# A change to a kernel

A Trainium2 kernel in raw Bass. Each change is traced through the code before it is run; then its result is given, and at the end why.

## The inputs

The reference program's inputs, by name, type and shape:

~~~text
x: float32 [32, 64, 128]
ctx_768: float32 [32, 64, 96]
L0_xattn_Wq: float32 [128, 1024]
L0_xattn_Wk: float32 [96, 1024]
L0_xattn_Wv: float32 [96, 1024]
L0_xattn_Wo: float32 [1024, 128]
L0_xattn_bo: float32 [128]
L0_ffn_Wg: float32 [128, 16]
L0_ffn_bg: float32 [16]
L0_ffn_W1: float32 [16, 128, 512]
L0_ffn_b1: float32 [16, 512]
L0_ffn_W2: float32 [16, 512, 128]
L0_ffn_b2: float32 [16, 128]
L1_xattn_Wq: float32 [128, 128]
L1_xattn_Wk: float32 [128, 96]
L1_xattn_Wv: float32 [128, 96]
L1_xattn_Wo: float32 [128, 128]
L1_xattn_bo: float32 [128]
L1_ffn_Wqkv: float32 [6, 128, 3072]
L1_ffn_q_scale: float32 [6, 64]
L1_ffn_k_scale: float32 [6, 64]
L1_ffn_Wo: float32 [6, 1024, 128]
L1_ffn_ln_g: float32 [6, 128]
L1_ffn_ln_b: float32 [6, 128]
L1_ffn_W1: float32 [6, 128, 682]
L1_ffn_b1: float32 [6, 682]
L1_ffn_W2: float32 [6, 341, 128]
L1_ffn_b2: float32 [6, 128]
~~~

## The kernel

This version passes the check below. Parts that the changes do not touch are left out, as marked.

~~~python
from contextlib import ExitStack
import numpy as np
import concourse.bass as bass
from concourse import mybir
F32 = mybir.dt.float32
BF16 = mybir.dt.bfloat16
I32 = mybir.dt.int32
ALU = mybir.AluOpType
ACT = mybir.ActivationFunctionType
AX_X = mybir.AxisListType.X
P = 128
D = 128
BATCH, SEQ = 32, 64
TILES = BATCH * SEQ // P
CTX_D = 96
HEADS, HEAD_D = 16, 64
INNER = HEADS * HEAD_D
PAIRS = HEADS // 2
XHEADS, XHEAD_D = 4, 32
EXPERTS, HIDDEN = 16, 512
CAP = BATCH * SEQ // EXPERTS
SLOTS = EXPERTS * CAP
DEPTH = 6
WINDOW = 32
FF = D * 4 * 2 // 3
FF_CHUNKS = 3
# ... lines 27 to 31 left out
C_IDENT, C_SHIFT, C_TRI, C_ONES, C_MASK = 0, 128, 256, 384, 512
C_ROPE, C_EXPERT, C_END = 1024, 1280, 1296
B_MOE1, B_FF1, B_LNG, B_LNB, B_END = 0, 64, 100, 106, 112
# ... lines 35 to 38 left out
class Queue:
    def __init__(self, counts):
        self.steps, self.waited, self.counts = [], {}, counts
    def wait(self, *marks):
        for m in marks:
            if isinstance(m, (list, tuple)):
                self.wait(*m)
            elif m is not None and self.waited.get(m.sem, 0) < m.value:
                self.waited[m.sem] = m.value
                self.steps.append((None, m.sem, m.value))
    def do(self, instruction, sem=None, by=1):
        self.steps.append((instruction, sem, by))
        if sem is None:
            return None
        self.counts[sem] = self.counts.get(sem, 0) + by
        return Mark(sem, self.counts[sem])
# ... lines 55 to 62 left out
class Ring:
    def __init__(self, buffers):
        self.buffers, self.free, self.turn = buffers, [[] for _ in buffers], -1
    def take(self):
        self.turn = (self.turn + 1) % len(self.buffers)
        free, self.free[self.turn] = self.free[self.turn], None
        assert free is not None, "a buffer is taken before its last use is written down"
        return self.turn, self.buffers[self.turn], free
    def done(self, n, *marks):
        self.free[n] = list(marks)
def build(nc, t, out):
    counts = {}
    pe, act, dve, pool, sp = (Queue(counts) for _ in range(5))
    ctx = ExitStack()
    with ctx:
        def sb(name, shape, dt=F32):
            return ctx.enter_context(nc.sbuf_tensor(name, shape, dt))
        x = sb("x", [P, TILES, D])
        x_in = sb("x_in", [P, TILES, D])
        ctx_t = sb("ctx_t", [CTX_D, BATCH * SEQ])
        const = sb("const", [P, C_END])
        cols = sb("cols", [P, B_END])
        rows = sb("rows", [1, R_END])
        scales = sb("scales", [P, 2, DEPTH, HEAD_D])
        rope = sb("rope", [P, DEPTH, 4, HEAD_D])
        mask_b = sb("mask_b", [P, 512], BF16)
        ident_b = sb("ident_b", [P, P], BF16)
        tri_b = sb("tri_b", [P, P], BF16)
        ones_b = sb("ones_b", [P, P], BF16)
        w_in = [sb(f"w_in{n}", [P, 3 * INNER]) for n in range(2)]
        w_out = [sb(f"w_out{n}", [P, PAIRS, D]) for n in range(2)]
        w_ff1 = [sb(f"w_ff1{n}", [P, 2 * FF_CHUNKS, P]) for n in range(2)]
        w_ff2 = [sb(f"w_ff2{n}", [P, FF_CHUNKS, D]) for n in range(2)]
        wx = sb("wx", [P, 4, D])
# ... lines 97 to 103 stand in the diff
        r_sq = ring("sq", 2, [P, INNER])
        r_cos = ring("cos", 4, [P, INNER])
        r_sin = ring("sin", 2, [P, INNER])
        r_norm = ring("norm", 2, [P, 3, 2, HEADS])
        wide_rings = {
            "q": ring("qt", 1, [P, PAIRS, P]), "k": ring("kt", 1, [P, PAIRS, P]), "v": ring("v", 4, [P, INNER]),
            "p": ring("p", 2, [P, INNER]), "pt": ring("pt", 1, [P, INNER]), "ot": ring("ot", 1, [P, PAIRS, P])}
        narrow_rings = {
            "q": ring("xqt", 2, [P, 1, P]), "k": ring("xkt", 2, [P, 1, P]), "v": ring("xv", 3, [P, D]),
            "p": ring("xp", 2, [P, 2 * P]), "pt": ring("xpt", 1, [P, 2 * P]), "ot": ring("xot", 1, [P, 1, P])}
        rings_of = {"A": wide_rings, "L": wide_rings, "X": narrow_rings}
        r_soft = ring("soft", 5, [P, 3 * HEADS])
        r_ffx = ring("ffx", 1, [P, GROUP * P])
        r_gate = ring("gate", 2, [P, GROUP * P])
        r_hid = ring("hid", 1, [P, FF_CHUNKS, GROUP * P])
        r_big = Ring([ctx.enter_context(nc.psum_tensor(f"big{i}", [P, 1024], F32)) for i in range(3)])
        r_small = Ring([ctx.enter_context(nc.psum_tensor(f"small{i}", [P, 512], F32)) for i in range(2)])
        ident = const[:, C_IDENT:C_IDENT + P]
        shift = const[:, C_SHIFT:C_SHIFT + P]
        ones_row = const[0:1, C_ONES:C_ONES + P]
        m_const = sp.do(lambda e: e.dma_start(const[:, :], t["const"]), "const_loaded", 16)
        x_loaded = []
        x_d = t["x"].rearrange("(t p) d -> p t d", p=P)
        for q in range(4):
            a, b = 4 * q, 4 * q + 4
            x_loaded += 4 * [sp.do(lambda e, a=a, b=b: e.dma_start(x[:, a:b, :], x_d[:, a:b, :]),
                                   f"x_loaded{q}", 16)]
        for n, name in enumerate(("wq", "wk", "wv")):
            k = D if n == 0 else CTX_D
            m_wa = sp.do(lambda e, n=n, k=k, name=name: e.dma_start(
                w_in[1][0:k, n * INNER:(n + 1) * INNER], t[name]), "first_weights", 16)
        m_wa = sp.do(lambda e: e.dma_start(
            w_out[1][:, :, :], t["wo"].rearrange("(j p) n -> p j n", p=P)), "first_weights", 16)
        m_ctx = sp.do(lambda e: e.dma_start(ctx_t[:, :], t["ctx_t"]), "context_loaded", 16)
        for dst, src in ((cols[:, :], t["cols"]), (rows[:, :], t["rows"]), (wx[:, :, :], t["wx"]),
                         (wg[:, :], t["wg"]), (scales[:, :, :, :], t["scales"].to_broadcast([P, 2, DEPTH, HEAD_D]))):
            m_param = sp.do(lambda e, dst=dst, src=src: e.dma_start(dst, src), "parameters_loaded", 16)
        layer_free = [[], []]
        layer_loaded = {}
        def load_layer(n):
            b = n % 2
            sp.wait(layer_free[b])
            sem = f"layer_weights{b}"
            sp.do(lambda e: e.dma_start(w_in[b][:, :], t["wqkv"][n]), sem, 16)
            sp.do(lambda e: e.dma_start(w_out[b][:, :, :], t["lwo"][n].rearrange("(j p) n -> p j n", p=P)), sem, 16)
            sp.do(lambda e: e.dma_start(w_ff1[b][:, :, :], t["ff1"][n]), sem, 16)
            layer_loaded[n] = sp.do(lambda e: e.dma_start(
# ... lines 151 to 153 left out
        for dst, at, n in ((mask_b, C_MASK, 512), (ident_b, C_IDENT, P), (tri_b, C_TRI, P), (ones_b, C_ONES, P)):
            m_bf = dve.do(lambda e, dst=dst, at=at, n=n: e.tensor_copy(dst[:, :], const[:, at:at + n]), "bf16_constants")
        pool.wait(m_const, m_param)
        for n in range(DEPTH):
            for s in range(2):
                base = const[:, C_ROPE + 2 * s * HEAD_D:C_ROPE + 2 * (s + 1) * HEAD_D]
                m_rope = pool.do(lambda e, n=n, s=s, base=base: e.tensor_tensor(
                    rope[:, n, 2 * s, :], base[:, 0:HEAD_D], scales[:, s, n, :], ALU.mult), "rope_tables")
                half = HEAD_D // 2
                for h in range(2):
                    m_rope = pool.do(lambda e, n=n, s=s, base=base, h=h: e.tensor_tensor(
                        rope[:, n, 2 * s + 1, h * half:(h + 1) * half],
                        base[:, HEAD_D + h * half:HEAD_D + (h + 1) * half],
                        scales[:, s, n, (1 - h) * half:(2 - h) * half], ALU.mult), "rope_tables")
        x_ready = list(x_loaded)
        x_read = [[] for _ in range(TILES)]
        exp_tables = lambda: act.do(lambda e: e.preload_act_table_set("natural_log_exp_and_others"))
        exp_tables()
        def norm_factors(src, mark):
            sn, st, sfree = r_stat.take()
            dve.wait(mark, sfree)
            m = dve.do(lambda e: e.bn_stats(st[:, 0:6], src), "norm_stats")
            dve.wait(m)
            m = dve.do(lambda e: e.bn_aggr(st[:, 6:8], st[:, 0:6]), "norm_stats")
            act.wait(m)
            m = act.do(lambda e: e.activation(st[:, 8:9], st[:, 7:8], ACT.Ln, bias=st[:, 9:10]), "log")
            act.wait(m)
            m = act.do(lambda e: e.activation(st[:, 8:9], st[:, 8:9], ACT.Exp, scale=-0.5), "inverse_root")
            return sn, st, m
        def layer_norm(src, factors, place=None):
            sn, st, m = factors
            n, xn, free = r_xn.take() if place is None else (None, None, None)
            dve.wait(m, free)
            dst = xn[:, :] if place is None else place
            m = dve.do(lambda e: e.tensor_scalar(dst, src, st[:, 6:7], st[:, 8:9], ALU.subtract, ALU.mult),
                       "normalized")
            r_stat.done(sn, m)
            return n, xn, m
        for st in r_stat.buffers:
            m_eps = dve.do(lambda e, st=st: e.memset(st[:, 9:10], LN_EPS), "epsilon")
        act.wait(m_eps)
        floor_shift = sb("floor_shift", [P, 1])
        m_fs = dve.do(lambda e: e.memset(floor_shift[:, :], 0.5 * LN_SHIFT * float(np.log(2.0))), "epsilon")
        act.wait(m_fs)
        def transposed(src, mark):
            ps_n, ps, ps_free = r_small.take()
            pe.wait(mark, ps_free, m_const)
            m_read = pe.do(lambda e: e.transpose(ps[:, 0:P], src, ident), "tile_turned")
            n, xt, free = r_xt.take()
            act.wait(m_read, free)
            m = act.do(lambda e: e.activation(xt[:, :], ps[:, 0:P], ACT.Copy), "tile_copied")
            r_small.done(ps_n, m)
            return n, xt, m, m_read
        def evacuate(ps_n, ps, width, ring_to, mark, sem):
            n, dst, free = ring_to.take()
            flat = dst[:, :] if len(dst.shape) == 2 else dst[:, :, :].rearrange("p a b -> p (a b)")
            act.wait(mark, free)
# ... lines 211 to 219 stand in the diff
            i = s["tile"]
            ps_n, ps, ps_free = r_small.take()
            pe.wait(x_ready[i], ps_free)
            pe.do(lambda e: e.matmul(ps[0:64, 0:P], x[:, i, 0:64], ident, start=True, stop=True))
            m = pe.do(lambda e: e.matmul(ps[64:128, 0:P], x[:, i, 64:128], shift, start=True, stop=True),
                      "shifted")
            x_read[i] = [m]
            n, xt, free = r_xt.take()
            act.wait(m, free)
            m = act.do(lambda e: e.activation(xt[:, :], ps[:, 0:P], ACT.Copy), "tile_copied")
            r_small.done(ps_n, m)
            s["xt_n"], s["xt"], s["xt_m"] = n, xt, m
        def project_cross(s, which):
            i, first = s["tile"], s["kind"] == "A"
            n_out = PAIRS if first else 1
            ps_n, ps, free = r_big.take()
            pe.wait(free, s["xt_m"], m_ctx, m_wa if first else m_param)
            if which == "q":
                rhs, k = s["xt"][:, :], D
            else:
                rhs, k = ctx_t[:, i * P:(i + 1) * P], CTX_D
            off = 0 if which == "q" else INNER
            for j in range(n_out):
                lhs = w_in[1][0:k, off + j * P:off + (j + 1) * P] if first else wx[0:k, 0 if which == "q" else 1, :]
                m = pe.do(lambda e, j=j, lhs=lhs: e.matmul(ps[:, j * P:(j + 1) * P], lhs, rhs, start=True, stop=True),
                          "cross_projected" if j == n_out - 1 else None)
            if which == "q":
                r_xt.done(s["xt_n"], m)
            s[which + "_n"], s[which], s[which + "_m"] = evacuate(
                ps_n, ps, n_out * P, rings_of[s["kind"]][which], m, which + "_ready")
        def project_cross_v(s):
            i, first = s["tile"], s["kind"] == "A"
            ps_n, ps, free = r_big.take()
            pe.wait(free, m_ctx, m_wa if first else m_param)
            lhs = ctx_t[:, i * P:(i + 1) * P]
            if first:
# ... lines 256 to 259 left out
            else:
                m = pe.do(lambda e: e.matmul(ps[:, 0:D], lhs, wx[0:CTX_D, 2, :], start=True, stop=True), "v_projected")
            s["v_n"], s["v"], s["v_m"] = evacuate(ps_n, ps, INNER if first else D, rings_of[s["kind"]]["v"], m, "v_ready")
        def project_layer(s, which):
            b, col = s["layer"] % 2, {"q": 0, "k": 1, "v": 2}[which]
            ps_n, ps, free = r_big.take()
            pe.wait(free, s["xt_m"], layer_loaded[s["layer"]])
            for c in range(2):
                at = col * INNER + c * 512
                m = pe.do(lambda e, c=c, at=at: e.matmul(ps[:, c * 512:(c + 1) * 512], s["xt"][:, :],
                                                         w_in[b][:, at:at + 512], start=True, stop=True),
                          "rows_projected" if c else None)
            if which == "v":
                r_xt.done(s["xt_n"], m)
                s["v_n"], s["v"], s["v_m"] = evacuate(ps_n, ps, INNER, wide_rings["v"], m, "v_ready")
                return
            s[which + "_raw"] = evacuate(ps_n, ps, INNER, r_raw, m, "rows_raw")
        def rotate(s, which):
# ... lines 278 to 281 left out
            table = rope[:, s["layer"], 2 * col, None, :].to_broadcast([P, HEADS, HEAD_D])
            sine = rope[:, s["layer"], 2 * col + 1, :].rearrange("p (s d) -> p s d", s=2)[:, None, :, :].to_broadcast(
                [P, HEADS, 2, HEAD_D // 2])
            c_n, cs, c_free = r_cos.take()
            s_n, sn, s_free = r_sin.take()
            dve.wait(raw_m, c_free, s_free, m_rope)
            m_cos = dve.do(lambda e: e.tensor_tensor(heads(cs[:, :]), heads(raw[:, :]), table, ALU.mult), "rotated")
            m_sin = dve.do(lambda e: e.tensor_tensor(halves(sn[:, :]), halves(raw[:, :])[:, :, ::-1, :], sine, ALU.mult),
                           "rotated")
            pool.wait(m_sin)
            m_add = pool.do(lambda e: e.tensor_tensor(cs[:, :], cs[:, :], sn[:, :], ALU.add), "rotation_added")
            r_sin.done(s_n, m_add)
            s[which + "_raw"] = (raw_n, raw, raw_m, m_sin)
            s[which + "_rows"] = [c_n, cs, m_add]
        def square(s, which):
            raw_n, raw, raw_m, m_sin = s[which + "_raw"]
            sq_n, sq, sq_free = r_sq.take()
            act.wait(raw_m, sq_free)
            m = act.do(lambda e: e.activation(sq[:, :], raw[:, :], ACT.Square), "squared")
            r_raw.done(raw_n, m_sin, m)
            s[which + "_sq"] = (sq_n, sq, m)
        def sum_squares(s, which):
# ... lines 304 to 309 left out
            s["norm_m"] = dve.do(lambda e: e.tensor_reduce(
                nm[:, 0, col, :], sq[:, :].rearrange("p (h d) -> p h d", d=HEAD_D), AX_X, ALU.add), "norm_summed")
            r_sq.done(sq_n, s["norm_m"])
        def inverse_norms(s):
# ... lines 314 to 320 left out
            s["norm_m"] = act.do(lambda e: e.activation(nm[:, 2, :, :], nm[:, 1, :, :], ACT.Exp,
                                                        bias=floor_shift[:, :], scale=-0.5), "inverse_root")
        def scale_rows(s, which):
            c_n, cs, m_add = s[which + "_rows"]
            n_n, nm, _ = s["norm"]
# ... lines 326 to 334 left out
        def turn(s, which):
            c_n, cs, m_rows = s[which + "_rows"]
            ps_n, ps, free = r_big.take()
# ... lines 338 to 344 left out
        def scores(s):
# ... lines 346 to 351 left out
            ps_n, ps, free = r_big.take()
            pe.wait(free, s["q_m"], s["k_m"])
            qt, kt = s["q"], s["k"]
            if masked:
                pe.wait(m_bf)
# ... lines 357 to 390 left out
        def exponentials(s):
# ... lines 392 to 395 left out
        def normalize(s):
            p_n, p, t_n, sm, m, width, groups, _ = s["soft"]
# ... lines 398 to 409 left out
        def turn_probabilities(s):
            p_n, p, width = s["soft"][0], s["soft"][1], s["soft"][5]
            rings = rings_of[s["kind"]]
            ps_n, ps, free = r_big.take()
# ... lines 414 to 419 left out
        def weigh(s):
# ... lines 421 to 423 left out
            ps_n, ps, free = r_big.take()
            pe.wait(free, s["pt_m"], s["v_m"])
            for n in range(pairs):
                for h in range(2):
                    for b in range(2):
                        j = n
                        head = 2 * j + h
                        lo, at = (h * hd, b * 512 + j * SEQ) if wide else (head * hd, b * 512)
# ... lines 432 to 448 left out
        def output(s):
            i, kind = s["tile"], s["kind"]
            o = s["o"]
            ps_n, ps, free = r_small.take()
            pe.wait(free, s["o_m"], m_const, m_param)
            if kind != "L":
                at = R_BO0 if kind == "A" else R_BO1
# ... lines 456 to 463 left out
            dve.wait(m, x_read[i], x_ready[i])
            x_ready[i] = dve.do(lambda e: e.tensor_tensor(x[:, i, :], x[:, i, :], ps[:, 0:D], ALU.add), "x_updated")
            r_small.done(ps_n, x_ready[i])
            if kind == "X":
                pool.wait(x_ready[i])
                m_kept = pool.do(lambda e: e.tensor_copy(x_in[:, i, :], x[:, i, :]), "x_kept")
                dve.wait(m_kept)
                x_ready[i] = layer_norm(x[:, i, :], norm_factors(x[:, i, :], x_ready[i]), place=x[:, i, :])[2]
            s["done"] = m
        def ff_input(s):
            i = s["tile"]
            ps_n, ps, free = r_small.take()
            pe.wait(x_ready[i], free)
# ... lines 477 to 482 left out
            r_small.done(ps_n, m1)
            s["xs"] = (n, xs, norm_factors(xs[:, :], m2))
        def ff_norm(s):
            n, xs, factors = s["xs"]
            xn_n, xn, m = layer_norm(xs[:, :], factors)
            r_xs.done(n, m)
            s["xn"] = (xn_n, xn, m)
        def ff_turn(s):
            xn_n, xn, m = s["xn"]
            layer, g, k = s["layer"], s["group"], s["tile"] % GROUP
            ps_n, ps, free = r_small.take()
            pe.wait(m, free)
            m = pe.do(lambda e: e.transpose(ps[:, 0:P], xn[:, :], ident), "tile_turned")
            r_xn.done(xn_n, m)
            if k == 0:
                g["fx_n"], g["fx"], g["fx_free"] = r_ffx.take()
            act.wait(m, g["fx_free"], m_param)
            fx = g["fx"]
            g["fx_m"] = act.do(lambda e: e.activation(
                fx[:, k * P:(k + 1) * P], ps[:, 0:P], ACT.Identity, bias=cols[:, B_LNB + layer:B_LNB + layer + 1],
                scale=cols[:, B_LNG + layer:B_LNG + layer + 1]), "tile_copied")
            r_small.done(ps_n, g["fx_m"])
        def ff_hidden(s):
# ... lines 506 to 509 left out
            g["h_n"], hid, h_free = r_hid.take()
            g["h"] = hid
            for c in range(FF_CHUNKS):
                ps_n, ps, free = r_big.take()
# ... lines 514 to 518 left out
                at = B_FF1 + 2 * FF_CHUNKS * layer + c
                g_n, gate, g_free = r_gate.take()
                act.wait(m, g_free)
                m_g = act.do(lambda e, ps=ps, at=at, gate=gate: e.activation(
                    gate[:, :], ps[:, 0:512], ACT.Gelu,
                    bias=cols[:, at + FF_CHUNKS:at + FF_CHUNKS + 1]), "gated")
                dve.wait(m_g, h_free)
                g["h_m"] = dve.do(lambda e, ps=ps, at=at, gate=gate, c=c: e.scalar_tensor_tensor(
                    out=hid[:, c, :], in0=ps[:, 512:1024], scalar=cols[:, at:at + 1], in1=gate[:, :],
                    op0=ALU.add, op1=ALU.mult), "hidden_ready")
                r_gate.done(g_n, g["h_m"])
                r_big.done(ps_n, g["h_m"])
            exp_tables()
            r_ffx.done(g["fx_n"], m)
        def ff_output(s):
            layer, i, g = s["layer"], s["tile"], s["group"]
            k, hid = i % GROUP, g["h"]
            ps_n, ps, free = r_small.take()
            pe.wait(free, g["h_m"])
            at = R_FF2 + layer * D
            pe.do(lambda e: e.matmul(ps[:, 0:D], ones_row, rows[:, at:at + D], start=True, stop=False))
            for c in range(FF_CHUNKS):
                m = pe.do(lambda e, c=c: e.matmul(ps[:, 0:D], hid[:, c, k * P:(k + 1) * P], w_ff2[layer % 2][:, c, :],
                                                  start=False, stop=(c == FF_CHUNKS - 1)),
                          "ff_projected" if c == FF_CHUNKS - 1 else None)
            dve.wait(m, x_read[i])
            x_ready[i] = dve.do(lambda e: e.tensor_tensor(x[:, i, :], x[:, i, :], ps[:, 0:D], ALU.add), "x_updated")
            r_small.done(ps_n, x_ready[i])
            if k == GROUP - 1:
                r_hid.done(g["h_n"], m)
            if i == TILES - 1 and layer + 2 < DEPTH:
                layer_free[layer % 2] = [m]
                load_layer(layer + 2)
            if layer == DEPTH - 1:
                pool.wait(x_ready[i])
                m = pool.do(lambda e: e.tensor_tensor(x_in[:, i, :], x_in[:, i, :], x[:, i, :], ALU.add),
                            "result_ready")
                sp.wait(m)
# ... lines 557 to 568 stand in the diff
        answers = t["answers"]
        m_z = pool.do(lambda e: e.memset(zeros, 0.0), "zeros")
        sp.wait(m_z)
        d_v = dispatched.rearrange("(h p s) d -> h p (s d)", h=2, p=P)
        for h in range(2):
            m_clear = sp.do(lambda e, h=h: e.dma_start(d_v[h], zeros), "dispatch_cleared", 16)
        m_zero_row = sp.do(lambda e: e.dma_start(answers[SLOTS:SLOTS + 1, :], zeros_buf[0:1, 0, 0:D]), "zero_row", 16)
        r_hid.done(zeros_n, m_clear, m_zero_row)
        expert_w = {}
        def load_expert(e_id):
            n1, both, free1 = r_cos.take()
            n2, b2, free2 = r_b2.take()
            w1, w2 = both[:, 0:HIDDEN], both[:, HIDDEN:].rearrange("p (c d) -> p c d", d=D)
            sp.wait(free1, free2)
            sem = f"expert_weights{n1}"
            sp.do(lambda e: e.dma_start(w1, t["mw1"][e_id]), sem, 16)
            sp.do(lambda e: e.dma_start(b2[:, :], t["mb2"][e_id:e_id + 1, :]), sem, 16)
            m = sp.do(lambda e: e.dma_start(w2, t["mw2"][e_id].rearrange("(c p) d -> p c d", p=P)), sem, 16)
# ... lines 587 to 732 stand in the diff
                    if 0 <= step - lag < len(items):
                        stage(items[step - lag])
        project = lambda which: lambda s: (project_layer if s["kind"] == "L" else project_cross)(s, which)
        turn_of = lambda which: lambda s: turn(s, which)
# ... lines 737 to 801 stand in the diff
        sems = {name: ctx.enter_context(nc.semaphore(name)) for name in counts}
        block = ctx.enter_context(nc.Block())
        @block.sync
        def _(e):
            sp.play(e, sems)
        @block.scalar
        def _(e):
            act.play(e, sems)
        @block.gpsimd
        def _(e):
            pool.play(e, sems)
        @block.vector
        def _(e):
            dve.play(e, sems)
        @block.tensor
        def _(e):
            pe.play(e, sems)
def shape_constants():
    f = np.float32
    c = np.zeros((P, C_END), f)
    tok = np.arange(P)
    c[:, C_IDENT:C_IDENT + P] = np.eye(P)
    c[:, C_SHIFT:C_SHIFT + P] = (tok[:, None] + 1 == tok[None, :]) & (tok[None, :] % SEQ != 0)
    c[:, C_TRI:C_TRI + P] = tok[:, None] < tok[None, :]
# ... lines 826 to 839 left out
    c[:, C_EXPERT:C_EXPERT + EXPERTS] = np.arange(EXPERTS)
    return c
def kernel(**inputs):
# ... lines 843 to 846 left out
    ff1 = np.zeros((DEPTH, D, 2, FF_CHUNKS * P), np.float32)
    ff1[:, :, :, :FF] = v["L1_ffn_W1"].reshape(DEPTH, D, 2, FF)
    ffb = np.zeros((DEPTH, 2, FF_CHUNKS * P), np.float32)
    ffb[:, :, :FF] = v["L1_ffn_b1"].reshape(DEPTH, 2, FF)
    ff2 = np.zeros((DEPTH, FF_CHUNKS * P, D), np.float32)
    ff2[:, :FF] = v["L1_ffn_W2"]
    cols = np.concatenate([
        v["L0_ffn_b1"].reshape(EXPERTS * HIDDEN // P, P).T,
# ... lines 855 to 857 left out
    wx = np.zeros((P, 4, D), np.float32)
# ... lines 859 to 861 left out
    arrays = {
        "const": shape_constants(),
        "x": v["x"].reshape(-1, D),
        "ctx_t": np.ascontiguousarray(v["ctx_768"].reshape(-1, CTX_D).T),
        "wq": v["L0_xattn_Wq"], "wk": v["L0_xattn_Wk"], "wv": v["L0_xattn_Wv"], "wo": v["L0_xattn_Wo"],
        "cols": np.ascontiguousarray(cols), "rows": np.ascontiguousarray(rows), "wx": wx,
        "wg": v["L0_ffn_Wg"],
        "scales": np.stack([v["L1_ffn_q_scale"], v["L1_ffn_k_scale"]])[None],
        "wqkv": v["L1_ffn_Wqkv"], "lwo": v["L1_ffn_Wo"],
        "ff1": ff1.reshape(DEPTH, D, chunks, P), "ff2": ff2,
# ... lines 872 to 874 left out
    t = {name: nc.dram_tensor(name + "_dram", a.shape, mybir.dt.from_np(a.dtype), kind="ExternalInput").ap()
         for name, a in arrays.items()}
    t["dispatched"] = nc.dram_tensor("dispatched", [SLOTS, D], F32, kind="Internal").ap()
    t["answers"] = nc.dram_tensor("answers", [SLOTS + 1, D], F32, kind="Internal").ap()
    out = nc.dram_tensor("out_dram", [BATCH * SEQ, D], F32, kind="ExternalOutput").ap()
    build(nc, t, out)
    r = run_bass_kernel_spmd(nc, [{name + "_dram": a for name, a in arrays.items()}], core_ids=[0])
    return r.results[0]["out_dram"].reshape(BATCH, SEQ, D)
~~~

## The check

Each version is built for the chip and then run in the instruction-level simulator with its race detector on. The run must end, and the outputs must be finite and agree with the reference within bounds. A version can fail by a data race, a semaphore race, a deadlock, NaN or inf, wrong values, a read of memory that it has not written, or a refusal by the build. The simulator fills memory that was never written with NaN and refuses most reads of bytes that still belong to an earlier tile.

## Change 1, to the kernel above

~~~diff
--- before.py
+++ after.py
@@ -97,7 +97,7 @@
         wg = sb("wg", [D, EXPERTS])
         def ring(name, n, shape, dt=F32):
             return Ring([sb(f"{name}{i}", shape, dt) for i in range(n)])
-        r_stat = ring("stat", 4, [P, 12])
+        r_stat = ring("stat", 8, [P, 12])
         r_xn = ring("xn", 4, [P, D])
         r_xt = ring("xt", 5, [P, P])
         r_raw = ring("raw", 2, [P, INNER])
@@ -211,9 +211,11 @@
             m = act.do(lambda e: e.activation(flat[:, 0:width], ps[:, 0:width], ACT.Copy), sem)
             r_big.done(ps_n, m)
             return n, dst, m
-        def input_cross(s):
+        def input_factors(s):
             i = s["tile"]
-            n, xn, m = layer_norm(x[:, i, :], norm_factors(x[:, i, :], x_ready[i]))
+            s["factors"] = norm_factors(x[:, i, :], x_ready[i])
+        def input_turn(s):
+            n, xn, m = layer_norm(x[:, s["tile"], :], s["factors"])
             s["xt_n"], s["xt"], s["xt_m"], m_read = transposed(xn[:, :], m)
             r_xn.done(n, m_read)
         def input_layer(s):
@@ -557,12 +559,12 @@
                 s["stored"] = sp.do(lambda e: e.dma_start(out[i * P:(i + 1) * P, :], x_in[:, i, :]), "stored", 16)
         r_xs = ring("xs", 2, [P, D])
         logits = sb("logits", [P, TILES, EXPERTS])
-        onehot = sb("onehot", [P, TILES, EXPERTS])
+        work = ring("route_work", 2, [P, EXPERTS])
         onehot_b = sb("onehot_b", [P, TILES, EXPERTS], BF16)
+        chosen_b = sb("chosen_b", [P, TILES, EXPERTS], BF16)
         top = sb("top", [P, 8, TILES])
         slot = sb("slot", [P, 2, TILES], I32)
         r_b2 = ring("moe_b2", 4, [1, D])
-        r_row = ring("moe_row", 2, [P, D])
         zeros_n, zeros_buf, _ = r_hid.take()
         zeros = zeros_buf[:, 0:2, :].rearrange("p a b -> p (a b)")
         dispatched = t["dispatched"]
@@ -587,146 +589,168 @@
             expert_w[e_id] = (n1, w1, w2, n2, b2, m)
         for e_id in range(4):
             load_expert(e_id)
-        raw_logits = sb("raw_logits", [P, TILES, EXPERTS])
-        def route_norm(s):
+        def route_factors(s):
             i = s["tile"]
-            s["kept"] = layer_norm(x[:, i, :], norm_factors(x[:, i, :], x_ready[i]), place=x_in[:, i, :])[2]
+            s["factors"] = norm_factors(x[:, i, :], x_ready[i])
+        def route_turn(s):
+            i = s["tile"]
+            s["kept"] = layer_norm(x[:, i, :], s["factors"], place=x_in[:, i, :])[2]
+            s["rt_n"], s["rt"], s["rt_m"], _ = transposed(x_in[:, i, :], s["kept"])
         def route_logits(s):
             i = s["tile"]
-            xt_n, xt, m_t, _ = transposed(x_in[:, i, :], s["kept"])
             ps_n, ps, free = r_small.take()
-            pe.wait(m_t, free, m_param)
-            pe.do(lambda e: e.matmul(ps[:, 0:EXPERTS], xt[:, :], wg[:, :], start=True, stop=False))
+            pe.wait(s["rt_m"], free, m_param)
+            pe.do(lambda e: e.matmul(ps[:, 0:EXPERTS], s["rt"][:, :], wg[:, :], start=True, stop=False))
             m = pe.do(lambda e: e.matmul(ps[:, 0:EXPERTS], ones_row, rows[:, R_BG:R_BG + EXPERTS],
                                          start=False, stop=True), "logits_ready")
-            r_xt.done(xt_n, m)
+            r_xt.done(s["rt_n"], m)
             dve.wait(m)
-            s["logits"] = dve.do(lambda e: e.tensor_copy(raw_logits[:, i, :], ps[:, 0:EXPERTS]), "logits_copied")
+            s["logits"] = dve.do(lambda e: e.tensor_copy(logits[:, i, :], ps[:, 0:EXPERTS]), "logits_copied")
             r_small.done(ps_n, s["logits"])
-        def routed(tiles):
-            lgv = raw_logits[:, :, :]
-            m_l = [s["logits"] for s in tiles]
-            kept = [s["kept"] for s in tiles]
-            def chain(fn, *marks):
-                dve.wait(*marks)
-                m = dve.do(fn, "routing")
-                dve.wait(m)
-                return m
+        def chain(fn, *marks):
+            dve.wait(*marks)
+            m = dve.do(fn, "routing")
+            dve.wait(m)
+            return m
+        def route_choice(s):
+            i = s["tile"]
+            expert = const[:, C_EXPERT:C_EXPERT + EXPERTS]
+            w_n, w, w_free = work.take()
+            chain(lambda e: e.tensor_reduce(top[:, 0, i:i + 1], logits[:, i, :], AX_X, ALU.max), s["logits"], w_free)
+            chain(lambda e: e.tensor_scalar(w[:, :], logits[:, i, :], top[:, 0, i:i + 1], -64.0, ALU.is_ge, ALU.mult))
+            chain(lambda e: e.tensor_tensor(w[:, :], w[:, :], expert, ALU.add))
+            chain(lambda e: e.tensor_reduce(top[:, 3, i:i + 1], w[:, :], AX_X, ALU.min))
+            chain(lambda e: e.tensor_scalar(top[:, 3, i:i + 1], top[:, 3, i:i + 1], 64.0, None, ALU.add))
+            m = chain(lambda e: e.tensor_scalar(onehot_b[:, i, :], expert, top[:, 3, i:i + 1], None, ALU.is_equal))
+            s["choice"] = m
+            if i + 1 < TILES:
+                m = chain(lambda e: e.tensor_tensor(chosen_b[:, i + 1, :], chosen_b[:, i, :], onehot_b[:, i, :],
+                                                    ALU.add))
+            work.done(w_n, m)
+        def route_count(s):
+            i = s["tile"]
+            s["count_n"], ps, free = r_small.take()
+            s["count"] = ps
+            pe.wait(s["choice"], free, m_bf)
+            pe.do(lambda e: e.matmul(ps[:, 0:EXPERTS], tri_b[:, :], onehot_b[:, i, :], start=True, stop=False))
+            s["count_m"] = pe.do(lambda e: e.matmul(ps[:, 0:EXPERTS], ones_b[:, :], chosen_b[:, i, :],
+                                                    start=False, stop=True), "earlier_counted")
+        def route_slot(s):
+            i = s["tile"]
+            ps = s["count"]
+            w_n, w, w_free = work.take()
+            m = chain(lambda e: e.tensor_tensor(w[:, :], ps[:, 0:EXPERTS], onehot_b[:, i, :], ALU.mult),
+                      s["count_m"], w_free)
+            r_small.done(s["count_n"], m)
+            m = chain(lambda e: e.tensor_reduce(top[:, 4, i:i + 1], w[:, :], AX_X, ALU.add))
+            work.done(w_n, m)
+            chain(lambda e: e.tensor_scalar(top[:, 5, i:i + 1], top[:, 3, i:i + 1], float(CAP),
+                                            top[:, 4, i:i + 1], ALU.mult, ALU.add))
+            chain(lambda e: e.tensor_scalar(top[:, 6, i:i + 1], top[:, 4, i:i + 1], float(CAP), float(2 * SLOTS),
+                                            ALU.is_ge, ALU.mult))
+            chain(lambda e: e.tensor_tensor(top[:, 5, i:i + 1], top[:, 5, i:i + 1], top[:, 6, i:i + 1], ALU.add))
+            m = chain(lambda e: e.tensor_copy(slot[:, 0, i:i + 1], top[:, 5, i:i + 1]))
+            pool.wait(m, m_clear, s["kept"])
+            s["dispatched"] = pool.do(lambda e: e.indirect_dma_start(
+                out=dispatched, out_offset=bass.IndirectOffsetOnAxis(ap=slot[:, 0, i:i + 1], axis=0),
+                in_=x_in[:, i, :], in_offset=None, bounds_check=SLOTS - 1, oob_is_err=False), "dispatched", 16)
+            chain(lambda e: e.tensor_scalar(top[:, 7, i:i + 1], top[:, 5, i:i + 1], float(SLOTS), None, ALU.min))
+            s["slot"] = chain(lambda e: e.tensor_copy(slot[:, 1, i:i + 1], top[:, 7, i:i + 1]))
+        m_chosen = dve.do(lambda e: e.memset(chosen_b[:, 0, :], 0.0), "epsilon")
+        dve.wait(m_chosen)
+        def gates(tiles):
             whole = [P, TILES, EXPERTS]
-            spread = lambda n: top[:, n, :, None].to_broadcast(whole)
-            expert = const[:, C_EXPERT:C_EXPERT + EXPERTS]
-            experts = expert[:, None, :].to_broadcast(whole)
-            chain(lambda e: e.tensor_reduce(top[:, 0, :], lgv, AX_X, ALU.max), m_l)
-            m = chain(lambda e: e.tensor_tensor(logits[:, :, :], lgv, spread(0), ALU.subtract))
+            m = chain(lambda e: e.tensor_tensor(logits[:, :, :], logits[:, :, :],
+                                                top[:, 0, :, None].to_broadcast(whole), ALU.subtract))
             act.wait(m)
-            m_e = act.do(lambda e: e.activation(onehot[:, :, :], logits[:, :, :], ACT.Exp), "gate_exponentials")
-            chain(lambda e: e.tensor_reduce(top[:, 1, :], onehot[:, :, :], AX_X, ALU.add), m_e)
+            m = act.do(lambda e: e.activation(logits[:, :, :], logits[:, :, :], ACT.Exp), "gate_exponentials")
+            chain(lambda e: e.tensor_reduce(top[:, 1, :], logits[:, :, :], AX_X, ALU.add), m)
             chain(lambda e: e.reciprocal(top[:, 2, :], top[:, 1, :]))
-            chain(lambda e: e.tensor_scalar(logits[:, :, :], logits[:, :, :], 0.0, -64.0, ALU.is_ge, ALU.mult))
-            chain(lambda e: e.tensor_tensor(logits[:, :, :], logits[:, :, :], experts, ALU.add))
-            chain(lambda e: e.tensor_reduce(top[:, 3, :], logits[:, :, :], AX_X, ALU.min))
-            chain(lambda e: e.tensor_scalar(top[:, 3, :], top[:, 3, :], 64.0, None, ALU.add))
-            chain(lambda e: e.tensor_tensor(onehot[:, :, :], experts, spread(3), ALU.is_equal))
-            m = chain(lambda e: e.tensor_copy(onehot_b[:, :, :], onehot[:, :, :]))
+        QUARTER = EXPERTS // 4
+        tokens, replies = [], []
+        by_expert = lambda ap: ap.rearrange("(e p) d -> p e d", p=P)
+        def load_tokens(tiles):
+            sp.wait(tiles[-1]["dispatched"])
+            for h in range(2):
+                tokens.append(r_raw.take())
+                replies.append(r_sin.take())
+                for q in range(2):
+                    first = (2 * h + q) * QUARTER
+                    sp.wait(tokens[h][2])
+                    m = sp.do(lambda e, h=h, q=q, first=first: e.dma_start(
+                        tokens[h][1][:, q * QUARTER * D:(q + 1) * QUARTER * D].rearrange("p (e d) -> p e d", d=D),
+                        by_expert(dispatched[first * CAP:(first + QUARTER) * CAP, :])), f"tokens_loaded{2 * h + q}", 16)
+                    for s in experts[first:first + QUARTER]:
+                        s["tokens_m"] = m
+        def expert_turn(s):
+            h, k = divmod(s["expert"], EXPERTS // 2)
+            n, buf, _ = tokens[h]
+            s["xt_n"], s["xt"], s["xt_m"], m = transposed(buf[:, k * D:(k + 1) * D], s["tokens_m"])
+            if k == EXPERTS // 2 - 1:
+                r_raw.done(n, m)
+        def expert_hidden(s):
+            w1, xt = expert_w[s["expert"]][1], s["xt"]
+            ps_n, ps, free = r_big.take()
+            pe.wait(free, s["xt_m"], expert_w[s["expert"]][5])
+            for c in range(HIDDEN // P):
+                m = pe.do(lambda e, c=c: e.matmul(
+                    ps[:, c * P:(c + 1) * P], w1[:, c * P:(c + 1) * P], xt[:, :], start=True, stop=True),
+                    "expert_hidden" if c == HIDDEN // P - 1 else None)
+            r_xt.done(s["xt_n"], m)
+            s["h_n"], hb, h_free = r_sq.take()
+            s["h"] = hb
+            act.wait(m, h_free, m_param)
+            for c in range(HIDDEN // P):
+                at = B_MOE1 + s["expert"] * (HIDDEN // P) + c
+                m = act.do(lambda e, c=c, at=at: e.activation(
+                    hb[:, c * P:(c + 1) * P], ps[:, c * P:(c + 1) * P], ACT.Relu, bias=cols[:, at:at + 1]),
+                    "expert_relu")
+            r_big.done(ps_n, m)
+            s["h_m"] = m
+        def expert_output(s):
+            n1, _, w2, n2, b2, _ = expert_w[s["expert"]]
+            hb = s["h"]
             ps_n, ps, free = r_small.take()
-            pv = ps[:, 0:TILES * EXPERTS].rearrange("p (t e) -> p t e", e=EXPERTS)
-            pe.wait(m, free, m_bf)
-            pe.do(lambda e: e.matmul(pv, tri_b[:, :], onehot_b[:, :, :], start=True, stop=True))
-            for i in range(TILES - 1):
-                rest = TILES - 1 - i
-                m = pe.do(lambda e, i=i, rest=rest: e.matmul(
-                    pv[:, i + 1:, :], ones_b[:, :], onehot_b[:, i:i + 1, :].to_broadcast([P, rest, EXPERTS]),
-                    start=False, stop=True, skip_group_check=True), "earlier_counted" if rest == 1 else None)
-            chain(lambda e: e.tensor_tensor(logits[:, :, :], pv, onehot[:, :, :], ALU.mult), m)
-            m = chain(lambda e: e.tensor_reduce(top[:, 4, :], logits[:, :, :], AX_X, ALU.add))
+            pe.wait(free, s["h_m"])
+            pe.do(lambda e: e.matmul(ps[:, 0:D], ones_row, b2[:, :], start=True, stop=False))
+            for c in range(HIDDEN // P):
+                m = pe.do(lambda e, c=c: e.matmul(
+                    ps[:, 0:D], hb[:, c * P:(c + 1) * P], w2[:, c, :], start=False, stop=(c == HIDDEN // P - 1)),
+                    "expert_output" if c == HIDDEN // P - 1 else None)
+            r_b2.done(n2, m)
+            r_cos.done(n1, m)
+            r_sq.done(s["h_n"], m)
+            h, k = divmod(s["expert"], EXPERTS // 2)
+            n, y, y_free = replies[h]
+            dve.wait(m, y_free)
+            m = dve.do(lambda e: e.tensor_copy(y[:, k * D:(k + 1) * D], ps[:, 0:D]), "answer_copied")
             r_small.done(ps_n, m)
-            chain(lambda e: e.tensor_scalar(top[:, 5, :], top[:, 3, :], float(CAP), None, ALU.mult))
-            chain(lambda e: e.tensor_tensor(top[:, 5, :], top[:, 5, :], top[:, 4, :], ALU.add))
-            chain(lambda e: e.tensor_scalar(top[:, 6, :], top[:, 4, :], float(CAP), float(2 * SLOTS),
-                                            ALU.is_ge, ALU.mult))
-            chain(lambda e: e.tensor_tensor(top[:, 5, :], top[:, 5, :], top[:, 6, :], ALU.add))
-            chain(lambda e: e.tensor_copy(slot[:, 0, :], top[:, 5, :]))
-            chain(lambda e: e.tensor_scalar(top[:, 7, :], top[:, 5, :], float(SLOTS), None, ALU.min))
-            m = chain(lambda e: e.tensor_copy(slot[:, 1, :], top[:, 7, :]))
-            pool.wait(m, m_clear)
-            for i in range(TILES):
-                pool.wait(kept[i])
-                m_disp = pool.do(lambda e, i=i: e.indirect_dma_start(
-                    out=dispatched, out_offset=bass.IndirectOffsetOnAxis(ap=slot[:, 0, i:i + 1], axis=0),
-                    in_=x_in[:, i, :], in_offset=None, bounds_check=SLOTS - 1, oob_is_err=False), "dispatched", 16)
-            m_ans = []
-            sp.wait(m_disp)
-            rows_in = {}
-            def load_rows(e_id):
-                n, xr, free = r_row.take()
-                sp.wait(free)
-                rows_in[e_id] = (n, xr, sp.do(lambda e: e.dma_start(xr[:, :], dispatched[e_id * CAP:(e_id + 1) * CAP, :]),
-                                              f"slots_loaded{n}", 16))
-            load_rows(0)
-            for x_id in range(EXPERTS):
-                if x_id + 1 < EXPERTS:
-                    load_rows(x_id + 1)
-                n, xr, m = rows_in[x_id]
-                n1, w1, w2, n2, b2, m_w = expert_w[x_id]
-                xt_n, xt, m_t, m_read = transposed(xr[:, :], m)
-                r_row.done(n, m_read)
-                ps_n, ps, free = r_big.take()
-                pe.wait(free, m_t, m_w)
-                for c in range(HIDDEN // P):
-                    m = pe.do(lambda e, c=c, ps=ps, w1=w1, xt=xt: e.matmul(
-                        ps[:, c * P:(c + 1) * P], w1[:, c * P:(c + 1) * P], xt[:, :], start=True, stop=True),
-                        "expert_hidden" if c == HIDDEN // P - 1 else None)
-                r_xt.done(xt_n, m)
-                h_n, hb, h_free = r_sq.take()
-                act.wait(m, h_free)
-                for c in range(HIDDEN // P):
-                    at = B_MOE1 + x_id * (HIDDEN // P) + c
-                    m = act.do(lambda e, c=c, ps=ps, hb=hb, at=at: e.activation(
-                        hb[:, c * P:(c + 1) * P], ps[:, c * P:(c + 1) * P], ACT.Relu, bias=cols[:, at:at + 1]),
-                        "expert_relu")
-                r_big.done(ps_n, m)
-                ps_n, ps, free = r_small.take()
-                pe.wait(free, m)
-                pe.do(lambda e, ps=ps, b2=b2: e.matmul(ps[:, 0:D], ones_row, b2[:, :],
-                                                       start=True, stop=False))
-                for c in range(HIDDEN // P):
-                    m = pe.do(lambda e, c=c, ps=ps, hb=hb, w2=w2: e.matmul(
-                        ps[:, 0:D], hb[:, c * P:(c + 1) * P], w2[:, c, :], start=False, stop=(c == HIDDEN // P - 1)),
-                        "expert_output" if c == HIDDEN // P - 1 else None)
-                r_b2.done(n2, m)
-                r_cos.done(n1, m)
-                r_sq.done(h_n, m)
-                y_n, y, y_free = r_xn.take()
-                dve.wait(m, y_free)
-                m = dve.do(lambda e, y=y, ps=ps: e.tensor_copy(y[:, :], ps[:, 0:D]), "answer_copied")
-                r_small.done(ps_n, m)
+            if k % QUARTER == QUARTER - 1:
+                first, at = s["expert"] + 1 - QUARTER, (k + 1 - QUARTER) * D
                 act.wait(m)
-                m = act.do(lambda e, x_id=x_id, y=y: e.dma_start(answers[x_id * CAP:(x_id + 1) * CAP, :], y[:, :]),
-                           f"answer_stored{y_n}", 16)
-                r_xn.done(y_n, m)
-                m_ans.append(m)
-                if x_id + 4 < EXPERTS:
-                    load_expert(x_id + 4)
-            answered.extend(m_ans[-len(r_xn.buffers):])
+                m = act.do(lambda e: e.dma_start(
+                    by_expert(answers[first * CAP:(first + QUARTER) * CAP, :]),
+                    y[:, at:at + QUARTER * D].rearrange("p (e d) -> p e d", d=D)), "answers_stored", 16)
+                if k == EXPERTS // 2 - 1:
+                    r_sin.done(n, m)
+                answered.append(m)
+            if s["expert"] + 4 < EXPERTS:
+                load_expert(s["expert"] + 4)
         answered = []
-        def fetch_answer(s):
-            i = s["tile"]
-            n, y, free = r_back.take()
-            pool.wait(free, answered, m_zero_row)
-            m = pool.do(lambda e: e.indirect_dma_start(
-                out=y[:, :], out_offset=None, in_=answers,
-                in_offset=bass.IndirectOffsetOnAxis(ap=slot[:, 1, i:i + 1], axis=0),
-                bounds_check=SLOTS, oob_is_err=False), f"answer_fetched{n}", 16)
-            s["back"] = (n, y, m)
+        def fetch_answers(tiles):
+            pool.wait(tiles[-1]["dispatched"], tiles[-1]["slot"], answered, m_zero_row)
+            for s in tiles:
+                i = s["tile"]
+                s["back"] = pool.do(lambda e, i=i: e.indirect_dma_start(
+                    out=x_in[:, i, :], out_offset=None, in_=answers,
+                    in_offset=bass.IndirectOffsetOnAxis(ap=slot[:, 1, i:i + 1], axis=0),
+                    bounds_check=SLOTS, oob_is_err=False), f"answer_fetched{i % 4}", 16)
         def add_answer(s):
             i = s["tile"]
-            n, y, m = s["back"]
-            dve.wait(m)
+            dve.wait(s["back"])
             x_ready[i] = dve.do(lambda e: e.scalar_tensor_tensor(
-                out=x[:, i, :], in0=y[:, :], scalar=top[:, 2, i:i + 1], in1=x[:, i, :],
+                out=x[:, i, :], in0=x_in[:, i, :], scalar=top[:, 2, i:i + 1], in1=x[:, i, :],
                 op0=ALU.mult, op1=ALU.add), "x_updated")
-            r_back.done(n, x_ready[i])
-        r_back = ring("back", 4, [P, D])
         def run(stages):
             for step in range(max(len(items) + lag for _, items, lag in stages)):
                 for stage, items, lag in stages:
@@ -737,65 +761,78 @@
         first = [{"kind": "A", "tile": i} for i in range(TILES)]
         run([
             (scores, first, 2),
+            (route_logits, first, 5),
             (turn_probabilities, first, 3),
-            (input_cross, first, 0),
             (project("k"), first, 1),
+            (route_choice, first, 5),
             (exponentials, first, 2),
+            (input_factors, first, 0),
             (weigh, first, 3),
             (project("q"), first, 1),
             (normalize, first, 2),
-            (route_norm, first, 4),
+            (route_factors, first, 4),
+            (project_cross_v, first, 1),
+            (route_count, first, 5),
             (output, first, 3),
-            (project_cross_v, first, 1),
-            (route_logits, first, 4),
+            (route_slot, first, 5),
+            (input_turn, first, 0),
+            (route_turn, first, 4),
         ])
-        routed(first)
         layer_free[1] = [first[-1]["done"]]
+        experts = [{"expert": n} for n in range(EXPERTS)]
+        load_tokens(first)
+        gates(first)
+        run([
+            (expert_turn, experts, 0),
+            (expert_hidden, experts, 1),
+            (expert_output, experts, 2),
+        ])
+        fetch_answers(first)
         load_layer(1)
-        second = [{"kind": "X", "tile": i} for i in range(TILES)]
+        second = [{"kind": "X", "tile": i, "back": first[i]["back"]} for i in range(TILES)]
         groups = [[{} for _ in range(TILES // GROUP)] for _ in range(DEPTH)]
         layers = [{"kind": "L", "layer": n, "tile": i, "group": groups[n][i // GROUP]}
                   for n in range(DEPTH) for i in range(TILES)]
-        start = 8
+        start = 6
         of = lambda stage, which: lambda s: stage(s, which)
         run([
-            (fetch_answer, second, 0),
-            (add_answer, second, 2),
-            (input_cross, second, 3),
             (scores, layers, start + 2),
             (turn_probabilities, layers, start + 3),
-            (scores, second, 5),
+            (add_answer, second, 0),
+            (input_factors, second, 0),
+            (scores, second, 3),
             (project("q"), layers, start),
             (ff_input, layers, start + 4),
             (exponentials, layers, start + 2),
-            (exponentials, second, 5),
+            (exponentials, second, 3),
             (of(rotate, "q"), layers, start),
-            (turn_probabilities, second, 6),
+            (turn_probabilities, second, 4),
             (project("k"), layers, start),
             (normalize, layers, start + 2),
-            (normalize, second, 5),
+            (normalize, second, 3),
             (of(rotate, "k"), layers, start),
             (ff_norm, layers, start + 4),
             (of(square, "q"), layers, start),
             (weigh, layers, start + 3),
             (ff_hidden, layers, start + 5),
-            (project_cross_v, second, 4),
-            (project("q"), second, 4),
-            (project("k"), second, 4),
+            (input_turn, second, 1),
+            (project("k"), second, 2),
+            (project_cross_v, second, 2),
+            (project("q"), second, 2),
             (project("v"), layers, start),
             (of(square, "k"), layers, start),
             (of(sum_squares, "q"), layers, start),
+            (ff_output, layers, start + 8),
             (turn_of("q"), layers, start + 1),
             (turn_of("k"), layers, start + 1),
-            (weigh, second, 6),
+            (weigh, second, 4),
             (of(sum_squares, "k"), layers, start),
             (inverse_norms, layers, start),
             (of(scale_rows, "q"), layers, start),
             (of(scale_rows, "k"), layers, start),
-            (ff_output, layers, start + 8),
             (ff_turn, layers, start + 4),
             (output, layers, start + 3),
-            (output, second, 6),
+            (output, second, 4),
             (input_layer, layers, start - 1),
         ])
         sp.wait(layers[-1]["stored"])
~~~

### Trace

1. Hunks in order.
 - `r_stat` goes from 4 to 8 buffers of [P, 12].
 - `input_cross` is split into `input_factors` and `input_turn`, passing `s["factors"]`.
 - `onehot`, `raw_logits`, `r_row` and `r_back` go; the `work` ring (2) and `chosen_b` (bf16) come.
 - Routing is done per tile: `route_factors`, `route_turn`, `route_logits`, `route_choice`, `route_count`, `route_slot`. Semaphores include "routing", "earlier_counted", "dispatched".
 - `gates` does the softmax denominator in `logits`.
 - The experts become three stages. Tokens load into `r_raw` under `tokens_loaded0..3`; answers collect in `r_sin` and are stored under one semaphore, "answers_stored".
 - `fetch_answers` issues 16 gathers into `x_in` on `answer_fetched{i % 4}`; `add_answer` reads them.
 - The stage lists and lags are rewritten, and `start` goes from 8 to 6.

2. `r_stat`. `m_eps` becomes epsilon 8, `m_fs` 9, `m_chosen` 10, all increments by VectorE. In the second run an item's stat is held from `input_factors` (lag 0) to `input_turn` (lag 1). Between them come at most a few takes (`ff_input`, `output` for X, the next `input_factors`). Eight buffers do not come round to a held one.

3. `r_small`, two buffers, in the first run. Does `route_count` holding one across `output` exhaust the ring? Middle step: `route_logits` takes 0 and frees it, `route_count` takes 1 and keeps it, `output` takes 0 and frees it, `route_slot` frees 1 by `r_small.done(s["count_n"], m)`, `input_turn` takes 1, `route_turn` takes 0. The next step begins on 1, with the roles swapped. At the last step (20) only the lag-5 stages run. The assert in `take` does not fire.

4. `r_xt`, five buffers. `input_turn` and `route_turn` each take one, and the next step's `project("q")` and `route_logits` free them before the new takes. Two are held at once; closed by those `done` calls.

5. `chosen_b`. Tile 0: memset, `dve.wait(m_chosen)`, then the choices. `route_count(0)` waits `s["choice"]`, which VectorE issues after that wait. Tile i: `chosen_b[:, i, :]` is written by `route_choice(i-1)` and waited through `chain` before choice i. The last tile's write is skipped by `if i + 1 < TILES`. Counts stay at most 15, exact in bf16. The count group is one start/stop pair in one PSUM tile.

6. Operands. The new `tensor_scalar` forms mix a [P, 1] operand and an immediate; the Trainium skill's VectorE page permits either kind of scalar. `route_slot` takes one PSUM input, `ps`, beside an SBUF one, which is within the limit. Space shrinks: `onehot`, `raw_logits`, `r_row` and `r_back` free 1024 + 1024 + 1024 + 2048 bytes; 192 + 512 + 128 are added.

7. Dispatch. All 16 scatters share "dispatched", but the waits are on `tiles[-1]["dispatched"]` = 256, the total. An intermediate value is never waited on. `slot[:, 0]` is waited by `pool.wait(m, m_clear, s["kept"])`. Nothing is ambiguous here.

8. Tokens. Four loads have four semaphores, each with one increment of 16. `r_raw` and `r_sin` each have two buffers, unused by kind A, so both takes succeed; `experts` is defined before the call. Each quarter is 4 experts of 128 rows, [P, 512] into half of the 1024 columns.

9. Expert rings. `r_sq`: hidden(e) takes while e-1 is held, then output(e-1) frees it; two suffice. `r_cos`: `load_expert(e + 4)` follows `r_cos.done(n1, m)` of expert e, buffer e % 4. These hold.

10. "answers_stored". Experts 3, 7, 11, 15 each issue one `act.do(... e.dma_start ...)` on the same semaphore: marks 16, 32, 48, 64. `act.wait(m)` waits for the VectorE copy only, not for the previous store. Pool then does `pool.wait(... answered ...)`, and `Queue.wait` turns the list into four steps: >= 16, >= 32, >= 48, >= 64. Can >= 16 be met by a mixture? Yes: no line orders store 2 after the completion of store 1. The final >= 64 is the total, so the data is safe for the gathers, but the lower waits can be met by different increments. The old code gave each buffer its own `answer_stored{y_n}` and reused it only after a wait.

11. `answer_fetched{i % 4}`. `fetch_answers` has one `pool.wait` before the loop and none inside. Tiles 0, 4, 8, 12 all increment `answer_fetched0`, with marks 16, 32, 48, 64. Does anything complete tile 0's gather before tile 4's is issued? The old `pool.wait(free, ...)` on `r_back` did: its free mark was the VectorE add that had waited for the earlier gather. That wait is gone with the ring. The DMA page of the Trainium skill says a DMA adds to its semaphore engine by engine, and that two in flight on one semaphore let a wait for 16 pass before the first has fully landed.

12. Consequence. `add_answer` for tile 0 does `dve.wait(s["back"])`, i.e. `answer_fetched0 >= 16`, and reads `x_in[:, 0, :]`. Eight increments from tile 0 and eight from tile 4 meet it while part of tile 0 still holds its normalised input. The same holds for the other three semaphores. Only the last mark, 64, is unambiguous. This is a real exposure, not just a formal one.

13. Other uses of `x_in`. The gathers follow `tiles[-1]["dispatched"]` and all answers, so the scatters and transposes are finished. `x_kept` on Pool follows `x_ready[i]`, after `add_answer`. Apart from the semaphore meaning, the order is good.

14. Second-run lags. `xv` (3 buffers): taken at lag 2, freed by `weigh` at lag 4; three are held at most. `ff_output` now precedes `turn` but still follows `ff_hidden` in the list; `r_hid` is freed at step 4g + 11 relative to `start`'s base and taken again at 4g + 12. Waits always name marks already emitted on in-order queues, so no cycle appears.

15. Weighing. No build refusal, deadlock or unwritten read follows from the printed lines. The first ambiguous waits are Pool's on "answers_stored", followed by the harmful ones on `answer_fetched0..3`; both are present on every schedule as waits that several unordered DMAs can meet. A data race on `x_in` would be the secondary face of the same fault. The forecast is a semaphore race.

Verdict before the run: it fails with a semaphore race (chance of passing: 7 in 100).

### Result

The version failed with a semaphore race.

~~~text
SemaphoreRace: Pool (I-5192) waits for semaphore $156 answers_stored >= 16, which can be met by Activation (I-677) (incremented it to 16) and also by Activation (I-711) (incremented it to 32): on hardware the wait may pass after either.
~~~

## Trying a fix

Step 10 found it: Pool's answers_stored >= 16 can be met by Activation I-677 (to 16) or I-711 (to 32). Step 11 names the same slip on answer_fetched. Each transfer needs its own semaphore; r_sin.done must then name both stores of its half.

~~~diff
--- before.py
+++ after.py
@@ -731,8 +731,9 @@
                 m = act.do(lambda e: e.dma_start(
                     by_expert(answers[first * CAP:(first + QUARTER) * CAP, :]),
-                    y[:, at:at + QUARTER * D].rearrange("p (e d) -> p e d", d=D)), "answers_stored", 16)
+                    y[:, at:at + QUARTER * D].rearrange("p (e d) -> p e d", d=D)),
+                    f"answers_stored{s['expert'] // QUARTER}", 16)
+                answered.append(m)
                 if k == EXPERTS // 2 - 1:
-                    r_sin.done(n, m)
-                answered.append(m)
+                    r_sin.done(n, *answered[-2:])
             if s["expert"] + 4 < EXPERTS:
                 load_expert(s["expert"] + 4)
@@ -745,5 +746,5 @@
                     out=x_in[:, i, :], out_offset=None, in_=answers,
                     in_offset=bass.IndirectOffsetOnAxis(ap=slot[:, 1, i:i + 1], axis=0),
-                    bounds_check=SLOTS, oob_is_err=False), f"answer_fetched{i % 4}", 16)
+                    bounds_check=SLOTS, oob_is_err=False), f"answer_fetched{i}", 16)
         def add_answer(s):
             i = s["tile"]
~~~

Four stores and sixteen gathers each get a semaphore incremented by one DMA only, so every wait for 16 means that transfer has landed. Both stores of a half guard its r_sin buffer. The patch adds 3 + 12 = 15 semaphores; the message's index 156 suggests room below 256, though the full count is not printed. No wait is added between gathers, so no cycle appears. A second fault hidden by the first remains the main risk. Chance of passing: 85 in 100.

The patched version passed the check.

The run confirms that the patched version passes in the simulator; it was not run on a chip. The patch cures both faults and keeps the overlaps. "Each transfer needs its own semaphore" is false for the stores: one wait for the total, 64, would do. "`r_sin.done` must then name both stores" is false too: `add_answer` already puts VectorE behind them. No run tested either hunk alone.

## Why change 1 failed

The message shows the fault: the wait for 16 can be met by an increment that it did not count, and that increment is ordered neither after the wait nor after the increment that it counted. Only the total needs every increment. Before the change, `y_free` stood between stores that reused a semaphore, and `free` in `fetch_answer` between such gathers. On a chip the shared store semaphore alone harms nothing, since Pool waited for 64 before any gather; the gathers' shared semaphores could give `add_answer` stale rows.

The trace in hindsight. Step 10 decided it, and it also found that the final 64 keeps the data safe. Steps 11 and 12 named a second fault, on `answer_fetched{i % 4}`; no message shows it, but the patched version no longer has it. Step 14 leans on left-out lines: the release of "v" in `weigh` and the condition at the top of `ff_hidden`. The patched version's pass, with the same stage lists, supports the closing of steps 3, 4, 9 and 14 for the simulator.

To carry over. When several DMAs without waits between them come to share one semaphore, check every mark that is waited on, in lists too: a mark below their total is safe only where every increment that it leaves out is ordered after the wait or after the increments that it counts, or where the waiting engine is already ordered behind the increments that it counts. When a ring is removed, list the waits its `free` marks supplied between DMAs on a reused semaphore.
